# A change to a kernel

A Trainium2 kernel in Tile. Each change is traced through the code before it is run; then its result is given, and at the end why.

## The inputs

From the reference program:

~~~python
kernel_name = 'mk_gnn_resnorm_d1_gnn_r8_859a8e'
_drawn_inputs = setup_inputs
def setup_inputs(seed: int=0):
    np.random.seed(seed)
    _w = jnp.asarray
    def _rec_inputs():
        import jax
        import jax.numpy as jnp
        _gk = jax.random.key(seed)
        x = -0.0003713 + 1 * jax.random.normal(jax.random.fold_in(_gk, 1), (12500, 128), jnp.float32)
        src = jax.random.randint(jax.random.fold_in(_gk, 2), (200000,), 0, 12500, jnp.int32)
        dst = jax.random.randint(jax.random.fold_in(_gk, 3), (200000,), 0, 12500, jnp.int32)
        _o = jnp.argsort(dst, stable=True)
        src = src[_o]
        dst = dst[_o]
        edge_type_8 = jax.random.randint(jax.random.fold_in(_gk, 12), (200000,), 0, 8, jnp.int32)
        return (x, src, dst, edge_type_8)
    x, src, dst, edge_type_8 = _rec_inputs()
    def _L0_gnn_setup():
        import jax, jax.numpy as jnp
        import numpy as np
        N_NODES = 12500
        N_EDGES = 200000
        HIDDEN = 128
        N_REL = 8
        N_BASES = 8
        N_LAYERS = 2
        def _rgcn_conv(x, src, dst, et, basis, comp, root, bias):
            W = jnp.einsum('rb,bio->rio', comp, basis)
            xw = jnp.einsum('ni,rio->nro', x, W)
            msgs = xw[src, et]
            seg = dst * N_REL + et
            summed = jax.ops.segment_sum(msgs, seg, num_segments=N_NODES * N_REL)
            cnt = jax.ops.segment_sum(jnp.ones((msgs.shape[0],), x.dtype), seg, num_segments=N_NODES * N_REL)
            mean = summed / jnp.maximum(cnt, 1.0)[:, None]
            agg = mean.reshape(N_NODES, N_REL, HIDDEN).sum(axis=1)
            return agg + x @ root + bias
        key = jax.random.key(seed)
        ks = jax.random.split(key, 8)
        x = jax.random.normal(ks[0], (N_NODES, HIDDEN), dtype=jnp.float32)
        edge_index = jax.random.randint(ks[1], (2, N_EDGES), 0, N_NODES, dtype=jnp.int64)
        edge_type = jax.random.randint(ks[2], (N_EDGES,), 0, N_REL, dtype=jnp.int64)
        s = 1.0 / np.sqrt(HIDDEN)
        basis = jax.random.normal(ks[3], (N_LAYERS, N_BASES, HIDDEN, HIDDEN), dtype=jnp.float32) * s
        comp = jax.random.normal(ks[4], (N_LAYERS, N_REL, N_BASES), dtype=jnp.float32) * (1.0 / np.sqrt(N_BASES))
        root = jax.random.normal(ks[5], (N_LAYERS, HIDDEN, HIDDEN), dtype=jnp.float32) * s
        bias = jnp.zeros((N_LAYERS, HIDDEN), dtype=jnp.float32)
        return {'x': x, 'edge_index': edge_index, 'edge_type': edge_type, 'basis': basis, 'comp': comp, 'root': root, 'bias': bias}
    _L0_gnn_all = _L0_gnn_setup()
    _L0_gnn_in = {k: v for k, v in _L0_gnn_all.items() if k in ('basis', 'comp', 'root', 'bias')}
    del _L0_gnn_all
    return {'x': x, 'src': src, 'dst': dst, 'edge_type_8': edge_type_8, 'L0_gnn_basis': _L0_gnn_in['basis'], 'L0_gnn_comp': _L0_gnn_in['comp'], 'L0_gnn_root': _L0_gnn_in['root'], 'L0_gnn_bias': _L0_gnn_in['bias']}
def setup_inputs(seed=0):
    import zlib
    import numpy as np
    out = dict(_drawn_inputs(seed))
    spreads = {'L0_gnn_bias': (0.0, 0.1)}
    factors = {}
    for name, (base, spread) in spreads.items():
        noise = np.random.default_rng([zlib.crc32(name.encode()), seed]).standard_normal(out[name].shape)
        drawn = base * np.exp(spread * noise) if base else spread * noise
        out[name] = jnp.asarray(drawn.astype(out[name].dtype))
    for name, factor in factors.items():
        out[name] = (out[name] * factor).astype(out[name].dtype)
    return out
~~~

## The kernel

This version passes the check below. Parts that the changes do not touch are left out, as marked.

~~~python
from contextlib import ExitStack
import concourse.bass as bass
import concourse.tile as tile
from concourse import mybir
from concourse.masks import make_identity
from concourse._compat import with_exitstack
F32 = mybir.dt.float32
F16 = mybir.dt.float16
I32 = mybir.dt.int32
U8 = mybir.dt.uint8
BF16 = mybir.dt.bfloat16
AF = mybir.ActivationFunctionType
ALU = mybir.AluOpType
AX = mybir.AxisListType
PSUM = bass.MemoryType.PSUM
DRAM = bass.MemoryType.DRAM
# ... lines 17 to 30 left out
):
    nc = tc.nc
    P = 128
    N, D = x.shape
    E = src.shape[0]
    L, NB = basis.shape[0], basis.shape[1]
    R = comp.shape[1]
    NT = (N + P - 1) // P
# ... lines 39 to 47 left out
    const = ctx.enter_context(tc.tile_pool(name="g_const", bufs=1))
    dram = ctx.enter_context(tc.tile_pool(name="g_dram", bufs=1, space=DRAM))
# ... lines 50 to 54 left out
    with tc.tile_pool(name="g_edges", bufs=1) as ep:
# ... lines 56 to 67 left out
        nc.vector.scalar_tensor_tensor(key_f, fa, float(R), etf, op0=ALU.mult, op1=ALU.add)
# ... lines 69 to 74 left out
        nc.vector.scalar_tensor_tensor(hk_f, fb, float(R), etf, op0=ALU.mult, op1=ALU.add)
# ... lines 76 to 79 left out
    earlier = const.tile([P, P], F32, name="earlier")
    nc.vector.tensor_scalar(earlier, jmp, 0.0, None, op0=ALU.is_lt)
# ... lines 82 to 101 left out
    w_sb = const.tile([P, L, R + 1, D], F32, name="w_sb")
# ... lines 103 to 107 left out
    def weights():
        with tc.tile_pool(name="g_wload", bufs=1) as wp:
# ... lines 110 to 197 left out
        last = l == L - 1
# ... lines 199 to 251 left out
    with tc.tile_pool(name="g_cntp", bufs=1, space=PSUM) as cp:
        cnt = cp.tile([P, 2, 512], F32, name="cnt")
        with tc.tile_pool(name="g_zp", bufs=1) as zp:
# ... lines 255 to 267 left out
class Plan:
    def __init__(self, tc, lanes):
        nc = tc.nc
        self.engines = {"PE": nc.tensor, "ACT": nc.scalar, "DVE": nc.vector, "POOL": nc.gpsimd, "SP": nc.sync}
# ... lines 272 to 283 left out
    def mark(self, eng):
        self.signals[eng].add(self.count[eng])
    def add(self, eng, emit, reads=(), writes=(), lane=None, n=1, after=()):
# ... lines 287 to 305 left out
        if lane is not None:
# ... lines 307 to 311 left out
            step = 16 * n
        else:
            proc, step = eng, 1
            if eng == "PE":
                raw.pop(eng, None)
                war.pop(eng, None)
# ... lines 318 to 338 left out
        self.count[proc] += step
# ... lines 340 to 345 left out
    last = None
    banks = ("ps", "py", "po", "pt", "ct")
    def emit(self):
        value = {e: {a: i + 1 for i, a in enumerate(sorted(s))} for e, s in self.signals.items()}
        end = max(i for i, op in enumerate(self.ops) if op[2] == "SP")
        for i, (proc, at, eng, emit, waits) in enumerate(self.ops):
# ... lines 352 to 355 left out
            ins = emit()
            if proc != eng:
                for x in ins if isinstance(ins, list) else [ins]:
                    x.then_inc(self.sems[proc], 16)
            elif at in value[eng]:
                ins.then_inc(self.sems[eng], 1)
    def landed(self, stores):
        for p in self.last:
            if (p[0] in ("hw", "aq")) == stores:
                self.engines["SP"].wait_ge(self.sems[p], self.count[p])
class Ring:
    def __init__(self, pool, n, shape, dtype, name):
        self.name, self.at = name, 0
        self.tiles = n if pool is None else [pool.tile(shape, dtype, name=f"{name}{i}") for i in range(n)]
    def take(self):
        i = self.at
        self.at = (i + 1) % len(self.tiles)
        return self.tiles[i], (self.name, i)
@with_exitstack
def ordered_path(
# ... lines 376 to 385 left out
    bias: bass.AP,
    out: bass.AP,
):
    nc = tc.nc
    P = 128
    N, D = x.shape
    E = src.shape[0]
    L, NB = basis.shape[0], basis.shape[1]
    R = comp.shape[1]
    NT = (N + P - 1) // P
# ... lines 396 to 414 left out
    S = 8
# ... lines 416 to 423 left out
    DONE = NT - 4
# ... lines 425 to 428 left out
    NGR = NT // 3
    SIZE = [3] * (NGR - NT % 3) + [4] * (NT % 3)
# ... lines 431 to 434 left out
    GU = TU * BU
# ... lines 436 to 438 left out
    LATER = NT - 6
# ... lines 440 to 449 left out
    assert D == P and R * K == P and B == BF + 1 and 1 < TL and LAST < P and BF % 4 == 0 and Q == G and N % 2 == 0
    assert ROUTED[-1] < NQ - 4 and LATER % TURN == 0 and SORT + NR + 8 < NG - 16
    assert NTL * BU == NGR and NU * TU == NTL and sum(SIZE) == NT and NGR * CAP <= 8 * P
    main = slice(HALO, HALO + P)
    const = ctx.enter_context(tc.tile_pool(name="const", bufs=1))
    dram = ctx.enter_context(tc.tile_pool(name="dram", bufs=1, space=DRAM))
    psum = ctx.enter_context(tc.tile_pool(name="psum", bufs=1, space=PSUM))
    def keep(shape, dtype, name):
        return const.tile(shape, dtype, name=name)
# ... lines 459 to 464 stand in the diff
    w = keep([P, B * P], F32, "w")
    near = keep([P, B * P], F32, "near")
    pos = keep([P, B, 2 * R], F32, "pos")
    w_sb = keep([P, L, R + 1, D], F32, "w_sb")
    bias_t = keep([P, L], F32, "bias_t")
    eps = keep([P, 1], F32, "eps")
# ... lines 471 to 486 left out
    b_f = early(L * NB * D, F32, "b_sb", [("b_sb", l) for l in range(L)])
# ... lines 488 to 493 left out
    arena = keep([P, max(at, NT * P)], F32, "arena")
    hT = arena[:, :NT * P]
# ... lines 496 to 500 left out
    turns = Ring(None, [f(arena).rearrange("p (b c) -> p b c", b=4) for f in tu_f], None, None, "tu")
    eqs = Ring(None, [f(arena).rearrange("p (s b c) -> p s b c", s=S4, b=4) for f in eq_f], None, None, "eq")
    def h_cells(j):
        return [("h", j)] + [c for a, b, cells in over.values() if a < (j + 1) * P and b > j * P for c in cells]
    room = [NT * P]
    room_c = [c for a, b, cells in over.values() if b > NT * P for c in cells]
# ... lines 507 to 554 left out
    rows_r = Ring(const, AHEAD + 2, [P, Q, D], F32, "rows")
    dm_t = keep([P, 2, Q * 2 * P], F32, "dm")
    sT_r = Ring(const, 2, [P, R, G, K], F32, "sT")
    pl_r = Ring(const, 3, [P, 2 * P], F32, "pl")
    ys_r = Ring(const, 4, [P, D], F32, "ys")
    carry_r = Ring(const, 2, [P, P], F32, "carry")
# ... lines 561 to 563 left out
    yr_r = Ring(const, 2, [P, R, D], F32, "y_row")
    xg_r = Ring(const, 2, [P, S, D], F32, "x_g")
    wide_r = Ring(const, 2, [P, GN], F32, "wide")
    st_r = Ring(const, 2, [P, S, nc.vector.BN_STATS_DIM + nc.vector.BN_AGGR_DIM + 1], F32, "st")
    bank = psum.tile([P, 4 * P], I32, name="cols")
# ... lines 569 to 571 left out
    y_full = (psum.tile([P, 4, P], F32, name="y"), ("py", 0))
    y_b = [(y_full[0][:, 0, :], y_full[1])]
# ... lines 574 to 578 left out
    fix = keep([P, 3], F32, "fix")
    fix_i = keep([P, 1], I32, "fix_i")
    real = keep([P, B], F32, "real")
    part_f = keep([P, 1], F32, "part_f")
    span = keep([P, B], F32, "span")
    lsp = keep([P, 2], F32, "lsp")
# ... lines 585 to 590 stand in the diff
    by = {"SP": nc.sync, "ACT": nc.scalar}
    engine_of = {"SP": mybir.EngineType.SP, "ACT": mybir.EngineType.Activation}
    offsets = {}
    plan = Plan(tc, {"hw": 8, "aq": 4, "gq": 4, "sr": 8, "ar": 8})
    plan.seen, plan.last = {}, {}
    def vec(emit, reads=(), writes=()):
        plan.add("DVE", emit, reads, writes)
    def act(emit, reads=(), writes=()):
        plan.add("ACT", emit, reads, writes)
    def pe(emit, reads=(), writes=()):
        plan.add("PE", emit, reads, writes)
    def pool(emit, reads=(), writes=()):
        plan.add("POOL", emit, reads, writes)
    def load(out_t, in_t, reads=(), writes=(), q="SP"):
        e = nc.sync if q == "SP" else nc.scalar
        plan.add(q, lambda: e.dma_start(out_t, in_t), reads, writes, lane="hw" if q == "SP" else "aq")
# ... lines 607 to 610 left out
    def in_turn(emits):
        def emit():
            for e in emits:
# ... lines 614 to 622 left out
    y_done = [("y_d", j) for j in range(NT - 2)] + [("y_d", j, k) for j in (NT - 2, NT - 1) for k in (0, 1)]
    def single_lists(l):
        for i, (_, at_l, ts) in enumerate(SINGLES):
# ... lines 626 to 630 left out
            picked = ids[:, ts.start:ts.start + n * ts.step].rearrange("p (n k) -> p n k", k=ts.step)[:, :, 0]
# ... lines 632 to 634 left out
            plan.mark("DVE")
            load(bass.AP(tensor=off_d[i].tensor, offset=off_d[i].offset, ap=[[1, P], [P, n], [1, 1]]),
                 offs[i].unsqueeze(2), [("offs", i)], [("off", i)])
    def single_rows(l, o):
        for i, (e, at_l, ts) in enumerate(SINGLES):
# ... lines 640 to 642 left out
            for k, t in enumerate(ts):
                for c in range(P // RC):
                    if (t - ts.step - 2 * Q + c * ts.step * RC // P) // Q != o:
                        continue
                    b = hw_b[e][k % 2].bitcast(U8)
                    def emit(e=e, i=i, k=k, c=c, b=b, t8=t8):
                        a = c * RC % RL
                        if a == 0:
                            _, offsets[e] = nc.values_load_multi_w_load_instructions(
                                off_d[i][k:k + 1, c * RC:c * RC + RL], engines=[engine_of[e]],
                                min_val=0, max_val=4 * D * (t8.shape[0] - 1),
                                skip_runtime_bounds_check_because="sources and relations name rows of the table")
                        return [by[e].dma_start(b[c * RC + j:c * RC + j + 1, :], bass.AP(
                            tensor=t8.tensor, offset=offsets[e][a + j], ap=[[4 * D, 1], [1, 4 * D]]))
# ... lines 657 to 667 left out
    def gather(l, q):
# ... lines 669 to 672 left out
        t, cell = rows_r.take()
# ... lines 674 to 676 left out
        reads = [("idy" if l else "idx", b)]
# ... lines 678 to 685 left out
        def some(i0, i1):
            def emit():
                ins = []
                if fixes:
                    ins.append(nc.gpsimd.indirect_dma_start(
                        out=fix_rows, out_offset=None, in_=y_d,
                        in_offset=bass.IndirectOffsetOnAxis(ap=fix_i[:, 0:1], axis=0)))
                for i in range(i0, i1):
                    if (l, i) in SINGLE:
                        continue
                    ins.append(nc.gpsimd.indirect_dma_start(
                        out=t[:, i - q * Q, :], out_offset=None, in_=table_t,
                        in_offset=bass.IndirectOffsetOnAxis(ap=ids[:, i:i + 1], axis=0)))
                return ins
            return emit
        i0, n = q * Q, in_quad(q)
        after = [("done", l)] if q >= NQ - LATE else []
        if q == NQ - 2:
            for h in range(2):
                plan.add("POOL", some(i0 + h * 4, i0 + h * 4 + 4), reads, [cell + (h,)], lane="gq", n=4, after=after)
        elif l == 1 and q == NQ - 1:
            for i in range(n):
                plan.add("POOL", some(i0 + i, i0 + i + 1), reads, [cell + (i,)], lane="gq", n=1, after=after)
        else:
            plan.add("POOL", some(i0, i0 + n), reads,
                     [cell + (0,), cell + (1,)] + (fix_rows_c if fixes else []), lane="gq",
                     n=n + fixes - len(singles_in(l, i0, i0 + n)), after=after)
    def gather_left(i):
        t, c = left_rows_b[i % len(left_rows_b)]
        def emit():
            ins = nc.gpsimd.indirect_dma_start(out=t, out_offset=None, in_=y_d,
                                               in_offset=bass.IndirectOffsetOnAxis(ap=idl[:, i:i + 1], axis=0))
            return [ins]
# ... lines 719 to 740 left out
    def weights(l, banks):
# ... lines 742 to 750 left out
        load(w_d[l].rearrange("(p i) o -> p (i o)", i=R), of, [oc + (0,), oc + (1,)], [("w_d", l)])
        load(w_sb[:, l, :R, :], w_d[l].rearrange("(r i) o -> i r o", r=R), [("w_d", l)], [("w", l, r) for r in range(R)])
# ... lines 753 to 758 left out
    def load_ends(b0, b1):
        for q, a, t, nm in (("ACT", dst, dx, "dx"), ("SP", et, ex, "ex")):
            load(t[:, b0:min(b1, BF), :], blocks(a, b0, min(b1, BF), -HALO, P + HALO), [],
                 [(nm, b) for b in range(b0, min(b1, BF))], q)
            if b1 == B:
                load(t[:TL - 1, BF, :], rows(a, BF * P, TL - 1, -HALO, P + HALO), [("pad", nm)], [(nm, BF)], q)
                load(t[TL - 1:TL, BF, :HALO + LAST], rows(a, T - 1, 1, -HALO, LAST), [("pad", nm)],
# ... lines 766 to 791 left out
        load(comp_sb, bass.AP(tensor=comp.tensor, offset=comp.offset, ap=[[0, P], [1, L * R * NB]]), [],
             ["comp"], "ACT")
# ... lines 794 to 839 left out
    def counts(i, alone=False):
# ... lines 841 to 879 left out
        rel, rc = turns.take()
# ... lines 881 to 933 left out
        bc = [("base", b) for b in range(B)]
# ... lines 935 to 1053 left out
    def rows_of(j):
        return min(P, N - j * P)
# ... lines 1056 to 1072 left out
    def onehot(l, q, g=None):
        if l == 1 and q < FULL and q not in ROUTED:
# ... lines 1075 to 1079 left out
            plan.mark("DVE")
# ... lines 1081 to 1083 left out
        if l == 1 and q in ROUTED:
            i = ROUTED.index(q)
            o, c = pl[q] = pl2_r.take()
            vec(lambda: nc.vector.tensor_scalar(o[:NW], cols[:NW], pos2[:NW, i:i + 1], None,
                                                op0=ALU.is_equal), ["cols", "pos2"], new(c))
            d, dc = left_dm_b[i % 2]
            vec(lambda: nc.vector.tensor_scalar(d, cols, left[:, i, 1:2], wl[:, i:i + 1], op0=ALU.is_equal,
                                                op1=ALU.mult), ["cols", left_b[1] + (i,), wl_b[1]], new(dc))
            plan.mark("DVE")
            return
        emits, reads, cells = [], ["cols"], []
        if q < NQ:
# ... lines 1096 to 1103 left out
            for i in range(q * Q, q * Q + in_quad(q)):
                emits.append(lambda i=i: nc.vector.tensor_scalar(
# ... lines 1106 to 1109 left out
        if g is not None and g >= 0:
            m = tiles_of(g) * K
            o, c = pl[g] = pl_r.take()
            emits.append(lambda: nc.vector.tensor_scalar(
# ... lines 1114 to 1116 left out
        for i, (e, r, c) in enumerate(between):
            emits.insert(2 * i + 1, e)
            reads += r
            cells += c
        between.clear()
        vec(in_turn(emits), reads, cells)
        plan.mark("DVE")
# ... lines 1124 to 1129 left out
    ends_at = [(j, rows_of(j)) for j in range((NX - 1) * S, NT)]
    assert len(ends_at) == 2
    def load_x(n):
# ... lines 1133 to 1135 left out
        t, c = xs[n] = xg_r.take()
        if n == NX - 1:
            for s, (j, p) in enumerate(ends_at):
                load(t[:p, s, :], x[j * P:j * P + p, :], [], [c])
            return
        load(t[:p, :k, :].rearrange("p s d -> p (s d)"), in_rows(x, n), [], [c])
# ... lines 1142 to 1144 left out
    def turn_x(n, h):
# ... lines 1146 to 1148 left out
        def first_step():
            t, c = xs[n]
            if h == 0:
                xT[n] = wide_r.take()
# ... lines 1153 to 1166 left out
    def x_cols(j):
        n = rows_of(j)
# ... lines 1169 to 1172 left out
    def means(o, half=None):
        t, c = rows_g[0, o]
        d, dc = dms[0, o]
        n = in_quad(o)
        def some(i0, i1):
            def emit():
                for i in range(i0, i1):
                    one = single(0, o * Q + i)
                    last = nc.tensor.matmul(s_b[i // 4][0][:, i % 4, :], t[:, i, :] if one is None else one[0],
                                            d[:, i, :], start=True, stop=True)
                return last
            return emit
        if half is not None:
            pe(some(4 * half, 4 * half + 4), [c + (half,)] + dc, [s_b[half][1], ("done", 0)])
        else:
            pe(some(0, n), [c + (0,), c + (1,)] + dc + [x for _, cs in singles_in(0, o * Q, o * Q + n) for x in cs],
               [s_b[h][1] for h in range(-(-n // 4))] + [("done", 0)])
        plan.mark("PE")
    def take_means(o, half=None):
        n = in_quad(o)
        if o not in sT:
            sT[o] = sT_r.take()
# ... lines 1195 to 1200 left out
    def product(g):
        nt = tiles_of(g)
        m = nt * K
        t, c = sT.pop(g)
        y, yc = ym[g] = y_b[0]
        def emit():
            for r in range(R):
                last = nc.tensor.matmul(y[:m], t[:, r, :nt, :].rearrange("p t k -> p (t k)"), w_sb[:, 0, r, :],
# ... lines 1209 to 1211 left out
    def take_product(g):
        m = tiles_of(g) * K
        y, yc = ym.pop(g)
        o, oc = ys[g] = ys_r.take()
        copy(o[:m], y[:m], [yc], [oc])
    def place(g):
        m = tiles_of(g) * K
        t, c = pl.pop(g)
        o, oc = ys.pop(g)
        k = two_blocks(g)
        opens = g == 0 or two_blocks(g - 1) != k
        last = g == NG - 1 or two_blocks(g + 1) != k
        if opens:
            b, bc = po_b[k % 2]
            acc[k] = b.rearrange("p t d -> p (t d)")[:, :2 * P], bc
        a, ac = acc[k]
        root_in = opens and k >= 0
        reads = [c, oc]
        if root_in:
            xt, xc = x_cols(k)
            reads += xc + [("w", 0, R)]
        def emit():
            ins = nc.tensor.matmul(a, o[:m], t[:m], start=opens, stop=last and not root_in)
            if root_in:
                ins = nc.tensor.matmul(a[:, :rows_of(k)], w_sb[:, 0, R, :], xt, start=False, stop=last)
            return ins
        pe(emit, reads, [ac])
        return k if last else None
    def finish(l, k, apart=False):
        n = rows_of(k)
        def first_step():
            a, ac = acc[k] if apart and k + 1 < NT else acc.pop(k)
            emits, reads, cells = [], [ac, ("bias_t", l)], []
            if k >= 0:
                vs[k] = a, ac
            if (l, k) == (1, NT - 1):
                return
            if k >= 0:
                t, c = carry.pop(k)
                emits.append(lambda: nc.vector.tensor_add(a[:, :n], a[:, :n], t[:, :n]))
# ... lines 1252 to 1258 stand in the diff
            if k < 0:
                return
            v, vc = vs.pop(k)
            h = hT[:, k * P:k * P + n]
            if l == 0:
                res, rc = x_cols(k)
                o, oc = h, h_cells(k)
            else:
                ht, hc = hb.pop(k)
                res, rc = ht[:, :n], [hc]
                g = k * P // GN
                if g not in wide:
                    wide[g] = wide_r.take()
                o, oc = wide[g][0][:, k * P % GN:k * P % GN + n], [wide[g][1] + (k,)]
            vec(lambda: nc.vector.scalar_tensor_tensor(o, v[:, :n], 0.0, res, op0=ALU.max, op1=ALU.add),
                [vc] + rc, oc)
        def carry_step():
            if k + 1 < NT:
                a, ac = acc[k]
                nt, ncell = carry[k + 1] = carry_r.take()
                vec(lambda: nc.vector.tensor_scalar(nt, a[:, P:], bias_t[:, l:l + 1], None, op0=ALU.add),
                    [ac, ("bias_t", l)], [ncell])
        return (first_step, second_step, carry_step)[:3 if apart else 2]
    def table(j):
        n = rows_of(j)
        yr, yrc = yr_r.take()
        split = j >= NT - 2
        def half(k, at_b=None):
            hb, bc = at_b or (s_b[k] if j == NT - 2 else ct_b if split and k == 1 else pt_b)
            def first_step():
                pe(lambda: nc.tensor.matmul(hb[:n].rearrange("p r d -> p (r d)"), hT[:, j * P:j * P + n],
                                            w_sb[:, 1, k * H:(k + 1) * H, :].rearrange("p r d -> p (r d)"),
                                            start=True, stop=True),
                   [("h", j)] + [("w", 1, r) for r in range(k * H, (k + 1) * H)], [bc])
            def second_step(copy=copy):
                if split and k == 1:
                    vec(lambda: nc.vector.tensor_copy(yr[:n, H:, :], hb[:n]), [bc], [yrc + (k,)])
                else:
                    copy(yr[:n, k * H:(k + 1) * H, :], hb[:n], [bc], [yrc + (k,)])
                if split:
                    load(y_d[j * P * R:(j * P + n) * R, :].rearrange("(p r) d -> p r d", r=R)[:, k * H:(k + 1) * H, :],
                         yr[:n, k * H:(k + 1) * H, :], [yrc + (k,)], [("y_d", j, k)])
                elif k == 1:
                    stores.append(lambda: load(
                        y_d[j * P * R:(j * P + n) * R, :].rearrange("(p r) d -> p (r d)", r=R),
                        yr[:n].rearrange("p r d -> p (r d)"), [yrc + (0,), yrc + (1,)], [("y_d", j)], "ACT"))
            return first_step, second_step
# ... lines 1306 to 1311 stand in the diff
    tri, every, zero_at = (b[0] for b in (tri_b, one_b, zero_b))
    tri, every = tri.bitcast(F16), every.bitcast(F16)
    grp = grp_b[0].bitcast(F16).rearrange("p (n k) -> p n k", k=Q)
    val = val_b[0].bitcast(F16).rearrange("p (n k v) -> p n k v", k=Q, v=6)
    left = left_b[0].rearrange("p (n v) -> p n v", v=4)
    idl, wl = idl_b[0].bitcast(I32), wl_b[0]
    nodes = nodes_b[0].bitcast(F16)[:, :4]
# ... lines 1319 to 1324 left out
    lo_d = dram.tile([NR, NGR, CAP], F16, name="lo_d")
    sc_d = dram.tile([NR, 2, NGR * CAP], F32, name="sc_d")
# ... lines 1327 to 1399 left out
    def groups_of(x):
        assert sorted_up
        o3, oc = hots_of(x)
        (r2, rc), r1 = run2(x), run1()
# ... lines 1404 to 1407 left out
        vec(lambda: nc.vector.tensor_tensor(r2, r1[:, 2:], r1[:, :Q], op=ALU.add), [run1_b[1]], [rc])
# ... lines 1409 to 1412 left out
    def earlier_of(x):
        b, bc = ct_b
        reads, emits = [tri_b[1], one_b[1]], []
# ... lines 1416 to 1419 left out
        if x < NR:
            (o3, oc), (r2, rc) = hots_of(x), run2(x)
            reads += [oc, rc]
            emits.append(lambda: sums(counts_in(b), o3[:, 1:], r2))
        if x > 0:
            f0, _, f2, _, fc = flags(x - 1)
            reads.append(fc)
            emits.append(lambda: sums(before_in(b), f0, f2))
        pe(in_turn(emits), reads, [bc])
    def ranks_of(x):
        (o3, oc), (vv, vc), (jt, jc), (ct, cc) = hots_of(x), v_b[x % 2], j_b, count_b
        f0, f1, f2, fw, fc = flags(x)
        b, bc = ct_b
# ... lines 1433 to 1436 left out
        rk, rc = rank_b
        vec(lambda: nc.vector.tensor_tensor(c3, b3, o3[:, 1:], op=ALU.mult), [bc, oc], [cc])
        vec(lambda: nc.vector.tensor_reduce(rk, c3, axis=AX.X, op=ALU.add), [cc], [rc])
        vec(lambda: nc.vector.tensor_scalar(f0, rk, float(CAP), None, op0=ALU.is_ge), [rc], [fc])
        vec(lambda: nc.vector.tensor_tensor(f1[:, 2:], f0, fw[:, :Q], op=ALU.add), [], [fc])
        vec(lambda: nc.vector.tensor_tensor(f2, f1[:, 2:], f1[:, :Q], op=ALU.add), [], [fc])
        vec(lambda: nc.vector.tensor_tensor(
            j3, cols[:, None, :CAP].to_broadcast([P, Q, CAP]), rk.unsqueeze(2).to_broadcast([P, Q, CAP]),
            op=ALU.is_equal), ["cols", rc], [jc])
# ... lines 1446 to 1448 left out
    def lefts_of(x):
        f0, _, _, _, fc = flags(x)
        b, bc = ct_b
        (lv, lc), (h, hc), (top, tc_) = lv_b, left_hot_b[x % 2], top_b
# ... lines 1453 to 1456 left out
        vec(lambda: nc.vector.tensor_tensor(
            h3, cols[:, None, 1:P + 1].to_broadcast([P, Q, P]), lv.unsqueeze(2).to_broadcast([P, Q, P]),
            op=ALU.is_equal), ["cols", lc], [hc])
    def slots_of(x):
        b, bc = y_full
        yf = b.rearrange("p t d -> p (t d)")
        r, l4 = yf[:NGR, 2 * P:2 * P + 3 * CAP], yf[:, 3 * P:3 * P + 4]
        reads, emits = [], []
        if x < NR:
# ... lines 1466 to 1468 left out
            emits += [lambda k=k: nc.tensor.matmul(r, o3[:, k + 1, :], v3[:, k, :], start=k == 0, stop=k == Q - 1)
                      for k in range(Q)]
        if x > 0:
            h, hc = left_hot_b[(x - 1) % 2]
            h3 = h.bitcast(F16).rearrange("p (t c) -> p t c", t=Q)
            reads += [hc, val_b[1]]
            emits += [lambda k=k: nc.tensor.matmul(l4, h3[:, k, :], val[:, x - 1, k, 2:], start=k == 0, stop=k == Q - 1)
                      for k in range(Q)]
        pe(in_turn(emits), reads, [bc])
        def take(copy=copy):
            if x > 0:
                copy(left[:, x - 1, :], l4, [bc], [left_b[1] + (x - 1,)])
            if x == NR:
                return
            (lo, lc), (sc, sc_c) = lo_b[x % 2], sc_b[x % 2]
            s3 = sc[:NGR].rearrange("p (v c) -> p v c", v=2)
            copy(lo.bitcast(F16)[:NGR], r[:, :CAP], [bc], [lc])
            copy(sc[:NGR], r[:, CAP:], [bc], [sc_c])
            def store():
                load(lo_d[x], lo.bitcast(F16)[:NGR], [lc], [("lo_d", x)], "ACT")
                load(sc_d[x].rearrange("v (g c) -> g v c", c=CAP), s3, [sc_c], [("sc_d", x)], "ACT")
            stores.append(store)
        copies.append(take)
# ... lines 1492 to 1539 left out
    dm2_r = Ring(None, [t.rearrange("p (i c) -> p i c", i=Q) for t, _ in dm2_t], None, None, "dm2")
    pl2_r = Ring(None, [t for t, _ in pl2_t], None, None, "pl2")
# ... lines 1542 to 1545 left out
    hb_b = [(t, ("hb", i)) for i, t in enumerate((id_k, id_r, jmp.bitcast(F32)))]
    old.update({("segw", i): ["comp", "sel"] for i in range(2)})
    old.update({("hb", i): ["id_k", "id_r", "jmp"] for i in range(3)})
# ... lines 1549 to 1554 left out
    hb = {}
    misc = po_b[1]
    def turn_rows(j0, b, bc):
        j1 = min(j0 + TURN, NT)
        def first_step():
            def emit():
                for j in range(j0, j1):
                    n = rows_of(j)
                    last = nc.tensor.transpose(b[:n, j - j0, :], hT[:, j * P:j * P + n], ident)
                return last
            pe(emit, [("h", j) for j in range(j0, j1)] + ["ident"], [bc])
        def second_step(copy=copy):
            parts = [(j0, j1)] if rows_of(j1 - 1) == P else [(j0, j1 - 1), (j1 - 1, j1)]
            for a, c in parts:
                n = rows_of(a)
                copy(hT[:n, a * P:c * P].rearrange("p (j d) -> p j d", d=P), b[:n, a - j0:c - j0, :], [bc],
                     [("h", j) for j in range(a, c)])
        return first_step, second_step
    def turn_last():
        for x, j0 in enumerate(range(LATER, NT, TURN)):
            a, b = turn_rows(j0, *(pt_b, y_full)[x])
            a()
            plan.mark("PE")
            b()
            plan.mark("ACT")
    def open_block(k):
        n = rows_of(k)
# ... lines 1582 to 1587 stand in the diff
        if i >= NR:
            return
        t, c = bits_b[i % 2]
        load(t.bitcast(F16), spread_of(lo_d[i].rearrange("g c -> (g c)")), [("lo_d", i)], new(c))
    def fetch_rows(i):
        if i >= NR:
            return
        t, c = rows2_b[i % 2]
        load(t[:2 * NTL], sc_d[i].rearrange("v (k c) -> (v k) c", c=P), [("sc_d", i)], new(c))
    def tiles_at(u):
        return range(u * TU, (u + 1) * TU)
    def compare(t):
# ... lines 1600 to 1603 left out
        (o, oc), (b, bc) = hot_b[t % 3], bits_b[i % 2]
        bits = b.bitcast(F16)
        more = [g for g in range(u * GU, (u + 1) * GU) if SIZE[g] > 3]
        emits = [lambda: nc.vector.tensor_tensor(
# ... lines 1608 to 1610 left out
        if more:
            c, m = more[0] * CAP, len(more) * CAP
            emits.append(lambda: nc.vector.tensor_tensor(
                o[:, 3 * n:3 * n + m], bits[:, c:c + m], nodes_p[:, 3:4].to_broadcast([P, m]), op=ALU.is_equal))
        vec(in_turn(emits), [bc, "numbers"], new(oc))
        plan.mark("DVE")
    def slots_in(t):
# ... lines 1618 to 1624 left out
        plan.mark("DVE")
    def unit_rows(i):
        (sg, sgc), (rt, rtc) = segw_b[i % 2], rows2_b[i % 2]
        b, bc = misc
        n = NTL
        yf = b.rearrange("p t d -> p (t d)")
        pe(lambda: nc.tensor.transpose(yf[:, :2 * n], rt[:2 * n], ident[:2 * n, :2 * n]), [rtc, "ident"], [bc])
        plan.mark("PE")
# ... lines 1633 to 1635 left out
        plan.mark("DVE")
    def pick_rows(t):
        i, u = t // NU, t % NU
        (o, oc), (g_, gc) = hot_b[t % 3], rows_b[t % 3]
        b, bc = pt_b
        gs = range(u * GU, (u + 1) * GU)
        wide = [g for g in gs if SIZE[g] > 3]
        def emit():
            for x, jj, k in ((x, jj, k) for x in range(TU) for jj in range(4) for k in range(BU)):
# ... lines 1645 to 1648 left out
                n = rows_of(j)
                c = jj * GU * CAP + (g - gs[0] if jj < 3 else wide.index(g)) * CAP
                last = nc.tensor.matmul(b[k * CAP:(k + 1) * CAP, x, :], o[:n, c:c + CAP],
                                        hT[:n, j * P:(j + 1) * P], start=jj == 0, stop=jj == SIZE[g] - 1)
            return last
        pe(emit, [oc] + [("h", j) for g in gs for j in range(FIRST_OF[g], FIRST_OF[g] + SIZE[g])], [bc])
        plan.mark("PE")
        copy(g_, b[:, :TU, :].rearrange("p t d -> p (t d)"), [bc], new(gc))
        plan.mark("ACT")
    seg_b = [y_full, po_b[0]]
    def add_up(t):
# ... lines 1660 to 1670 left out
        plan.mark("PE")
        if u == NU - 1:
            t_s, sc = sum_b[i % 2]
            for k, (b, bc) in enumerate(seg_b):
                copy(t_s[:, k * SEG:(k + 1) * SEG], b.rearrange("p t d -> p (t d)")[:, :SEG], [bc],
                     new(sc + (k,)) if (sc + (k,)) in old else [sc + (k,)])
                plan.mark("ACT")
# ... lines 1678 to 1680 left out
    def relate(i):
        t_s, sc = sum_b[i % 2]
        b, bc = misc
        pe(in_turn([lambda r=r: nc.tensor.matmul(
            b[:NW, 0, :], t_s[:, r * NW:(r + 1) * NW], w_sb[:, 1, r, :], start=r == 0, stop=r == R - 1)
            for r in range(R)]), [sc + (k,) for k in range(len(seg_b))] + [("w", 1, r) for r in range(R)], [bc])
        plan.mark("PE")
        o, c = ys[ROUTED[i]] = ys_r.take()
        copy(o[:NW], b[:NW, 0, :], [bc], [c])
        plan.mark("ACT")
# ... lines 1691 to 1713 left out
    def slot_numbers():
# ... lines 1715 to 1722 left out
        plan.mark("DVE")
# ... lines 1724 to 1735 left out
    def slot_sums(q):
        t, c = rows_g.pop((1, q))
        d, dc = dms2.pop(q)
        b, bc = ct_b
# ... lines 1740 to 1747 left out
        pe(emit, [c + (0,), c + (1,), dc] + [x for _, cs in singles_in(1, q * Q, q * Q + Q) for x in cs],
           [bc, ("done", 1)])
        plan.mark("PE")
        o, oc = ys[q] = ys_r.take()
        copy(o, m0, [bc], [oc])
        plan.mark("ACT")
    def place_sums(q, k, opens, last):
# ... lines 1755 to 1766 stand in the diff
            more.append((fix_rows, fix_dm))
        if q in ROUTED:
            i = ROUTED.index(q)
            (lt, lc), (ld, ldc) = left_rows_b[i % len(left_rows_b)], left_dm_b[i % 2]
# ... lines 1771 to 1781 stand in the diff
    def add_rows(q, k, opens, last, between_last=None):
        t, c = rows_g.pop((1, q))
# ... lines 1784 to 1806 stand in the diff
            ct, cc = carry.pop(k)
            for i in range(n):
                if i == n - 1:
                    pe(lambda: nc.tensor.matmul(a[:, :m], ident, ct[:, :m], start=False, stop=False),
                       [cc, "ident"], [ac])
                    between_last()
# ... lines 1813 to 1819 stand in the diff
        for i, ((_, p), (b, bc)) in enumerate(zip(ends_at, po_b)):
            pe(lambda i=i, p=p, b=b: nc.tensor.matmul(b[:p, 0, :], ident[:p, :p], xt[:p, i, :], start=True, stop=False),
               [xc, "ident"], [bc])
        k = NT - 1
        a, ac = acc[k] = acc_b[k % 2]
        m = rows_of(k)
        ht, hc = hb[k]
        pe(lambda: nc.tensor.matmul(a[:, :m], w_sb[:, 1, R, :], ht[:, :m], start=True, stop=False),
           [hc, ("w", 1, R)], [ac])
    def last_norm(i):
# ... lines 1830 to 1833 left out
        b, bc = po_b[i]
# ... lines 1835 to 1840 left out
        def stats():
            vec(lambda: nc.vector.bn_stats(t[:, :A], y), [bc], [sc + (i, 0)])
            vec(lambda: nc.vector.bn_aggr(t[:, A:A + M], t[:, :A]), [sc + (i, 0)], [sc + (i, 1)])
            act(lambda: nc.scalar.activation(t[:, A + M:], t[:, A + 1:A + 2], AF.Sqrt, bias=eps[:p]),
# ... lines 1845 to 1847 left out
        def scale():
            vec(lambda: nc.vector.tensor_scalar(z, y, t[:, A:A + 1], t[:, A + M:], op0=ALU.subtract, op1=ALU.mult),
                [sc + (i, 1), sc + (i, 3), bc, xc], [xc + (i,)])
            load(out[j * P:j * P + p, :], z, [xc + (i,)], [("out", NX - 1, i)], ("SP", "ACT")[i])
        return turn, stats, one_by, scale
    def norm(n):
# ... lines 1854 to 1856 left out
        st, sc = st_r.take()
# ... lines 1858 to 1860 left out
        b, bc = misc
        def turn(h, m):
# ... lines 1863 to 1866 left out
            pe(emit, [vc + (j,) for j in range(n * S, min(n * S + S, NT))] + ["ident"], [bc])
            plan.mark("PE")
        def add(h, m):
            zh = z[:, 4 * h:4 * h + m, :]
            vec(lambda: nc.vector.tensor_add(zh, b[:p, :m, :], zh), [bc, xc], [xc + (0,)])
            plan.mark("DVE")
# ... lines 1873 to 1878 left out
        def root_of():
            act(lambda: nc.scalar.activation(st[:p, :k, A + M], st[:p, :k, A + 1], AF.Sqrt, bias=eps[:p]),
# ... lines 1881 to 1887 left out
        def store():
            cut = p // 16 * 16
            for q, p0, p1 in (("SP", 0, cut), ("ACT", cut, p)):
                if p1 > p0:
                    load(in_rows(out, n)[p0:p1], xt[p0:p1, :k, :].rearrange("p s d -> p (s d)"), [xc + (0,)],
# ... lines 1893 to 1898 left out
    def load_flag():
        engines = {"PE": mybir.EngineType.PE, "ACT": mybir.EngineType.Activation, "DVE": mybir.EngineType.DVE,
# ... lines 1901 to 1931 left out
    for h in range(S // 4):
        for step in turn_x(0, h):
            step()
# ... lines 1935 to 1957 left out
    def batch(o):
        for step in copies:
            step()
        copies.clear()
        for g in late_y:
            take_product(g)
            plan.mark("ACT")
        late_y.clear()
        if o is not None:
            take_means(o)
            plan.mark("ACT")
        for step in stores:
            step()
        stores.clear()
    def end():
        for k, step in ending:
            step()
# ... lines 1975 to 1980 stand in the diff
        ending.clear()
    def close(k):
        if k is not None:
            a, b = finish(0, k)
            opened.append(a)
            ending.append((k, b))
    plan.lazy = True
    for o in range(NG - 3):
# ... lines 1989 to 2013 left out
        plan.mark("DVE")
# ... lines 2015 to 2018 left out
        opened.clear()
        if o > 0:
            product(o - 1)
            if o < SOLO:
                take_product(o - 1)
            else:
                late_y.append(o - 1)
        for step in behind:
# ... lines 2027 to 2032 stand in the diff
            plan.mark("PE")
            b()
            plan.mark("ACT")
        if o > 1:
            k = place(o - 2)
            close(k)
# ... lines 2039 to 2042 left out
        for i in range(2):
            if turned_to:
                here = pt_b
                a, b = turned_to.pop(0)
            elif tables and o >= TABLE and (i == 0 or len(tables) > 6 or o > NG - 16):
# ... lines 2048 to 2050 left out
                a, b = tables.pop(0)(here)
            else:
                break
            while copies and here is not ct_b:
                copies.pop(0)(vcopy)
# ... lines 2056 to 2062 left out
        plan.mark("PE")
    plan.lazy = False
    g = NG - 1
    assert parts is None and run(later, 1) and not turned_to
    def table_now():
        a, b = tables.pop(0)(pt_b)
# ... lines 2069 to 2071 left out
    def placed(o):
        close(place(o))
        for step in opened:
            step()
        opened.clear()
        end()
    for step in opened:
        step()
# ... lines 2080 to 2085 stand in the diff
    onehot(0, g, g - 3)
    while len(tables) > 2:
        table_now()
    means(g - 2)
    take_means(g - 2)
    placed(g - 3)
# ... lines 2092 to 2104 left out
    while tables:
        table_now()
    assert place(g) == NT - 1
    means(g - 1, 1)
    take_means(g - 1, 1)
    product(g - 1)
    take_product(g - 1)
    assert place(g - 1) == NT - 2
    for k in (NT - 2, NT - 1):
# ... lines 2114 to 2119 stand in the diff
    for _, b in halves:
        b()
    for q in range(AHEAD):
        gather(1, q)
    for n in range(2):
        load_x(n)
# ... lines 2126 to 2131 left out
    plan.lazy = True
    def opened_by(q):
        return q == 0 or sup(q - 1) != sup(q), q == NQ - 1 or sup(q + 1) != sup(q)
    for q in range(NQ):
# ... lines 2136 to 2138 left out
        plan.lazy = not near_end
# ... lines 2140 to 2142 left out
        opens, last = opened_by(q)
        if opens:
            acc[k] = acc_b[k % 2]
        if q == NQ - 1:
            last_st = st_r.take()
            turn, stats, one_by, scale = zip(*(last_norm(i) for i in range(2)))
            add_rows(q, k, opens, last, turn[0])
            stats[0]()
            for step in finish(1, k):
                step()
# ... lines 2153 to 2174 left out
        if q >= FULL:
            add_rows(q, k, opens, last)
# ... lines 2177 to 2181 left out
        if todo:
            todo.pop(0)()
        for i in range(2):
            for j, step in ending:
                step()
                plan.mark("DVE")
# ... lines 2188 to 2192 left out
            ending.clear()
            if q == NQ - 2:
                if i == 0:
                    add, close_it, carry_on = finish(1, k, True)
                    for step in (carry_on, add, close_it):
                        step()
# ... lines 2199 to 2206 left out
        while near_end and todo:
            todo.pop(0)()
    return plan
@with_exitstack
def kernel_body(
# ... lines 2212 to 2220 left out
    bias: bass.AP,
    out: bass.AP,
):
# ... lines 2224 to 2226 left out
    plan = ordered_path(tc, bad, x, src, dst, et, basis, comp, root, bias, out)
    every = [mybir.EngineType.PE, mybir.EngineType.Activation, mybir.EngineType.DVE, mybir.EngineType.Pool,
# ... lines 2229 to 2232 left out
    with tc.If(plan.redo > 0, label="redo"):
        with tc.tile_critical():
            plan.landed(True)
        general_path(tc, x, src, dst, et, basis, comp, root, bias, out)
# ... lines 2237 to 2260 left out
~~~

## The check

Each version is built for the chip and then run in the instruction-level simulator with its race detector on. The run must end, and the outputs must be finite and agree with the reference within bounds. A version can fail by a data race, a semaphore race, a deadlock, NaN or inf, wrong values, a read of memory that it has not written, or a refusal by the build. The simulator fills memory that was never written with NaN and refuses most reads of bytes that still belong to an earlier tile. Tile gives a tile its slot at its first write; tiles of one tag take their slots in the order in which the code first writes them, while other ready work may be reordered; a deadlock over slots is found when the kernel is built.

## Change 1, to the kernel above

~~~diff
--- before.py
+++ after.py
@@ -459,6 +459,7 @@
     y_d = dram.tile([N * R, D], F32, name="y_d")
     w_d = dram.tile([L, R * D, D], F32, name="w_d")
     h_d = dram.tile([NT, D, P], F32, name="h_d")
+    hr_d = dram.tile([NT, D, P], F32, name="hr_d")
     idx = keep([P, B * P], I32, "idx")
     idy = keep([P, B * P], I32, "idy")
     kr = keep([P, B * P], F32, "kr")
@@ -585,6 +586,8 @@
     off = keep([P, B], F32, "off")
     o2 = keep([P, B], F32, "o2")
     nb_f = keep([1, 1], F32, "nb_f")
+    hr_r = Ring(const, 2, [P, P], F32, "hr")
+    hr, rooted = {}, []
     hw_b = {e: [keep([P, D], F32, f"hw_{e}{i}") for i in range(2)] for e in {e: 0 for e, _, _ in SINGLES}}
     offs = [keep([P, len(ts)], I32, f"off{i}") for i, (_, _, ts) in enumerate(SINGLES)]
     off_d = [dram.tile([len(ts), P], I32, name=f"off_d{i}") for i, (_, _, ts) in enumerate(SINGLES)]
@@ -1252,7 +1255,12 @@
                 reads.append(c)
             if k + 1 < NT and not apart:
                 nt, ncell = carry[k + 1] = carry_r.take()
-                emits.append(lambda: nc.vector.tensor_scalar(nt, a[:, P:], bias_t[:, l:l + 1], None, op0=ALU.add))
+                if l == 1 and k + 1 < NT - 1:
+                    rt, rc = hr.pop(k + 1)
+                    emits.append(lambda: nc.vector.tensor_add(nt, a[:, P:], rt))
+                    reads.append(rc)
+                else:
+                    emits.append(lambda: nc.vector.tensor_scalar(nt, a[:, P:], bias_t[:, l:l + 1], None, op0=ALU.add))
                 cells.append(ncell)
             vec(in_turn(emits), reads, cells)
         def second_step():
@@ -1306,6 +1314,16 @@
         if not split:
             return [lambda at_b, k=k: half(k, at_b) for k in range(2)]
         return [half(0), half(1)]
+    def rooting(k):
+        n = rows_of(k)
+        b, bc = y_full[0][:, 1, :n], ("py", 1)
+        t, c = hr_r.take()
+        pe(lambda: nc.tensor.matmul(b, w_sb[:, 1, R, :], hT[:, k * P:k * P + n], start=True, stop=True),
+           [("h", k), ("w", 1, R)], [bc])
+        plan.mark("PE")
+        act(lambda: nc.scalar.activation(t[:, :n], b, AF.Identity, bias=bias_t[:, 1:2]), [bc, ("bias_t", 1)], [c])
+        plan.mark("ACT")
+        stores.append(lambda: load(hr_d[k][:, :n], t[:, :n], [c], [("hr_d", k)], "ACT"))
     todo, turned_to, tables, stores, copies = [], [], [], [], []
     acc_b = [(s_b[0][0].rearrange("p t d -> p (t d)")[:, :2 * P], s_b[0][1]),
              (s_b[1][0].rearrange("p t d -> p (t d)")[:, :2 * P], s_b[1][1])]
@@ -1582,6 +1600,9 @@
         t, c = hb_b[k % 3]
         load(t[:, :n], h_d[k][:, :n], [("h_d", k)], new(c))
         hb[k] = t, c
+        if k < NT - 1:
+            t, c = hr[k] = hr_r.take()
+            load(t[:, :n], hr_d[k][:, :n], [("hr_d", k)], [c])
     def spread_of(a):
         return bass.AP(tensor=a.tensor, offset=a.offset, ap=[[0, P], *a.ap])
     def fetch(i):
@@ -1755,12 +1776,8 @@
         t, c = pl.pop(q)
         o, oc = ys.pop(q)
         a, ac = acc[k]
-        root_in = opens and k >= 0
         reads = [c, oc]
         m = NW if q in ROUTED else P
-        if root_in:
-            ht, hc = hb[k]
-            reads += [hc, ("w", 1, R)]
         more = []
         if q == SOON // Q:
             reads += fix_rows_c + fix_dm_c
@@ -1771,11 +1788,9 @@
             reads += [lc, ldc]
             more.append((lt, ld))
         def emit():
-            ins = nc.tensor.matmul(a, o[:m], t[:m], start=opens, stop=last and not root_in and not more)
+            ins = nc.tensor.matmul(a, o[:m], t[:m], start=opens, stop=last and not more)
             for rows_m, dm_m in more:
-                ins = nc.tensor.matmul(a, rows_m, dm_m, start=False, stop=last and not root_in)
-            if root_in:
-                ins = nc.tensor.matmul(a[:, :rows_of(k)], w_sb[:, 1, R, :], ht[:, :rows_of(k)], start=False, stop=last)
+                ins = nc.tensor.matmul(a, rows_m, dm_m, start=False, stop=last)
             return ins
         pe(emit, reads, [ac])
         plan.mark("PE")
@@ -1784,23 +1799,16 @@
         d, dc = dms.pop((1, q))
         a, ac = acc[k]
         n = in_quad(q)
-        root_in = opens and k >= 0
-        more = []
-        if root_in:
-            ht, hc = hb[k][0][:, :rows_of(k)], hb[k][1]
-            more += [hc, ("w", 1, R)]
         def some(i0, i1):
             def emit():
                 for i in range(i0, i1):
                     ins = nc.tensor.matmul(a, t[:, i, :], d[:, i, :],
                                            start=(opens and i == 0), stop=(last and i == n - 1))
-                    if i == 0 and root_in:
-                        nc.tensor.matmul(a[:, :rows_of(k)], w_sb[:, 1, R, :], ht, start=False, stop=False)
                 return ins
             return emit
         if q == NQ - 2:
             for h in range(2):
-                pe(some(4 * h, 4 * h + 4), [c + (h,)] + dc + more, [ac, ("done", 1)])
+                pe(some(4 * h, 4 * h + 4), [c + (h,)] + dc, [ac, ("done", 1)])
         elif q == NQ - 1:
             m = rows_of(k)
             assert opens and last and k == NT - 1
@@ -1813,7 +1821,7 @@
                 pe(lambda i=i: nc.tensor.matmul(a[:, :m], t[:, i, :], d[:, i, :m], start=False, stop=i == n - 1),
                    [c + (i,)] + dc, [ac, ("done", 1)])
         else:
-            pe(some(0, n), [c + (0,), c + (1,)] + dc + more, [ac, ("done", 1)])
+            pe(some(0, n), [c + (0,), c + (1,)] + dc, [ac, ("done", 1)])
         plan.mark("PE")
     def first_sums():
         xt, xc = xs[NX - 1]
@@ -1975,6 +1983,8 @@
             if k >= 0:
                 stores.append(lambda k=k: load(h_d[k][:, :rows_of(k)], hT[:, k * P:k * P + rows_of(k)], [("h", k)],
                                                [("h_d", k)], "ACT"))
+                if k < NT - 1:
+                    rooted.append(k)
                 tables.extend(table(k))
             if k > 0 and k % TURN == TURN - 1 and k < LATER:
                 tables.append(lambda at_b, k=k: turn_rows(k + 1 - TURN, *at_b))
@@ -2027,6 +2037,8 @@
             pe(*step)
             plan.mark("PE")
         behind.clear()
+        if rooted:
+            rooting(rooted.pop(0))
         if len(tables) > 4 and (TABLE <= o < SORT - 2 or o >= SORT + NR + 4):
             a, b = tables.pop(0)(pt_b)
             a()
@@ -2080,6 +2092,8 @@
     opened.clear()
     batch(None)
     end()
+    while rooted:
+        rooting(rooted.pop(0))
     placed(g - 4)
     product(g - 3)
     take_product(g - 3)
@@ -2114,6 +2128,12 @@
         for step in finish(0, k, True):
             step()
         load(h_d[k][:, :rows_of(k)], hT[:, k * P:k * P + rows_of(k)], [("h", k)], [("h_d", k)])
+    while rooted:
+        rooting(rooted.pop(0))
+    rooting(NT - 2)
+    for step in stores:
+        step()
+    stores.clear()
     halves = table(NT - 2) + table(NT - 1)
     for a, _ in halves:
         a()
~~~

### Trace

1. The hunks, in order.
- New DRAM tile `hr_d` [98, 128, 128] F32 (N = 12500, NT = 98, last block 84 rows).
- New SBUF ring `hr_r`, two [128, 128] F32 tiles, cells ("hr", 0) and ("hr", 1); dict `hr`, list `rooted`.
- `finish.first_step`: for l == 1 and k + 1 < 97 the carry becomes `a[:, P:] + rt`, with `rt` from `hr.pop(k + 1)`.
- New `rooting(k)`: matmul into `y_full[0][:, 1, :n]` under cell ("py", 1), ScalarE Identity with bias into an `hr_r` tile, deferred store to `hr_d[k]`.
- `open_block`: loads `hr_d[k]` into an `hr_r` tile for k < 97.
- `place_sums`: root matmul and its reads `hc`, ("w", 1, R) removed.
- `add_rows`: the same removal.
- `end`: appends k to `rooted`.
- Main layer-0 loop: one `rooting` per trip, after `product(o - 1)` and `behind`.
- After the loop: drains `rooted`.
- Before `halves`: drains `rooted`, `rooting(96)`, flushes `stores`.

2. Space and operands. `hr_r` adds 2 × 512 = 1024 bytes per partition; the total cannot be formed from the printed lines. No PSUM tile is added. The matmul has a [128, 128] F32 stationary `w_sb[:, 1, R, :]`, a moving `hT` slice and a PSUM output of at most 128 columns. The activation reads PSUM, writes SBUF and takes a [128, 1] pointer bias. All three memories suit their engines.

3. Which bank does `rooting` use? `y_full = (psum.tile([P, 4, P], F32, name="y"), ("py", 0))` is 4 × 128 × 4 = 2048 bytes per partition, exactly one bank. Slice 0 (bytes 0 to 511) is `y_b[0]`, written by `product` under ("py", 0). Slice 1 (bytes 512 to 1023) is the new `b`, on all 128 partitions, under ("py", 1). One bank now carries two cell names. `Plan` derives its waits from the cells in `reads` and `writes`. It holds `banks = ("ps", "py", "po", "pt", "ct")`; the lines of `add` that use this tuple are left out. The printed cells use the second field as a bank number: `misc = po_b[1]`, `s_b[half][1]`, and every use of `y_full` passes ("py", 0) whatever slice it touches, as in `slots_of`, where `yf[:NGR, 2 * P:...]` and `yf[:, 3 * P:...]` are both written with `[bc]`. So ("py", 1) names a second bank that the bytes are not in.

4. What does the bank demand? The Trainium skill, "PSUM — Partial Sum Buffer", states that two different engines on one bank and quadrant at once collide, even at disjoint columns, and that the guard must go by bank, not by address.

5. A trip with o < SOLO. TensorE gets `product(o - 1)`: 8 matmuls into slice 0, writes `[yc]`. ScalarE gets `take_product(o - 1)`: `copy(o[:m], y[:m], [yc], [oc])`, waiting on the product. TensorE then gets the `behind` steps and the `rooting` matmul, with reads `[("h", k), ("w", 1, R)]` and writes ("py", 1). Does any of these cells order it after the copy out of slice 0? ("h", k) comes from the VectorE `scalar_tensor_tensor` that `end` runs; ("w", 1, R) from the weight load; ("py", 1) from the previous `rooting` activation, which precedes this copy on ScalarE. None names the copy. The matmul writes the bank while the copy may be reading it, unless a `behind` step happens to wait on it; those steps are built in lines left out.

6. A trip with o ≥ SOLO. `late_y.append(o - 1)` defers the copy to `batch`. On ScalarE the `rooting` activation comes first, then the deferred copy of slice 0. The next `product` waits on that copy through ("py", 0), and the ScalarE queue is strict FIFO, so this pair may be covered indirectly. The next `rooting` matmul follows that `product` on TensorE. The plain pair is therefore narrower here, but other users remain: step 7.

7. Trips where the sort runs. `slots_of(x)` writes `r` and `l4` in the same bank under ("py", 0), and its `take` copies are deferred through `copies.append(take)`. They run in `batch`. That ScalarE read of columns 256 onward has no cell in common with the next `rooting` matmul, but the `product` planned between them waits on it through ("py", 0), so this pair is covered indirectly, as in step 6. Conversely, a `slots_of` matmul issued after `rooting` writes ("py", 0) and does not wait on the activation, which reads ("py", 1): TensorE writes the bank while ScalarE reads it. This repeats on the sort trips that issue a `rooting`.

8. After the loop. `while rooted: rooting(...)` is followed by `placed(g - 4)` and `product(g - 3)`. `product` writes ("py", 0) and waits on the last copy of slice 0, issued by `batch(None)` before the activation. Nothing in its printed cells names the activation that reads slice 1. `placed(g - 4)` reads the `ys` that this same copy wrote. If `rooted` holds a block after `end()`, this pair is unordered. Also `turn_last` and `seg_b = [y_full, po_b[0]]` write slice 1 itself under ("py", 0), a cell that the last activation does not name.

9. Does `start=True` harm an open group? It clears the written-bits of the whole bank. `product` and `slots_of` each emit their group inside one `emit`, closed before `rooting` is issued, and matmuls complete in program order; data stays. The deferred copy still reads the right sums.

10. The ring `hr_r` in layer 0. The store is deferred to the next `batch`; one `rooting` per trip alternates tiles 0, 1, so the store of tile 0 is added before tile 0 is retaken. In the drains, three or more entries would overwrite a tile before its store is added; the count depends on omitted lines.

11. Reading `hT` in time. `turn_rows` overwrites `hT` in place, but it is queued in `tables` behind `table(k)`, and both share ("h", j) with `rooting`; at one block per trip `rooting(k)` is added soon after `end`, ahead of the turn as far as the printed order shows.

12. Layer 1. Blocks 0 to 95 get root plus bias through `hr.pop(k + 1)` when `apart` is false. `finish(1, k, True)` at q == NQ - 2 builds `carry[k + 1]` with the bias only; for k = 96 that is block 97, whose root is in `first_sums`. Whether `open_block(k + 1)` precedes the `pop` is in omitted lines. The removed reads of `hc` remain in `second_step`.

13. Weighing. The split of one bank into ("py", 0) and ("py", 1) leaves TensorE writes and ScalarE reads of that bank without a common cell, first in the early layer-0 trips and again through the sort. It is met before the ring overrun or any layer-1 value fault, both only possible. The forecast is a PSUM bank conflict reported as a data race.

Verdict before the run: it fails with a data race (chance of passing: 17 in 100).

### Result

The version failed with a data race.

~~~text
PsumBankConflict: PSUM bank conflict (core 0): PE WRITE(y_139) and the earlier Activation READ(y_139) both use PSUM bank 3, partitions 0-31, and nothing orders them: the earlier instruction is Activation instruction #46 and engine PE is only synchronized with Activation instructions through #45.
Prior Instruction I-1264 : ACT Activation wait:S[s_PE]>=50 out=[dt.float32@ys1_120_set:[[128, 128], [1, 128]]] in=[dt.float32@y_139_set:[[512, 128], [1, 128]], 0, 1, 0] func=ActivationFunctionType.Copy 
Current Instruction I-1281 :  PE Matmult wait:S[s_DVE]>=59 out=[dt.float32@y_139_set+128:[[512, 128], [1, 128]]] in=[dt.float32@arena_86_set:[[19072, 128], [1, 128]], dt.float32@w_sb_77_set+2176:[[2304, 128], [1, 128]]] start_tensor_calc=True stop_tensor_calc=True tile_size=(128, 128) tile_position=(0, 0)  update:S[s_PE]++1
~~~

## Trying a fix

Step 5 found it: I-1264, Activation #46, copies `y_139` into `ys1`; I-1281 writes `y_139` at +128, bank 3, while PE is synchronized only through #45. `rooting` needs `y_full[1]`, the bank's real cell. Step 10's ring overrun, likely in the drains, is mended by an immediate `hr_d` store.

~~~diff
--- before.py
+++ after.py
@@ -1317,5 +1317,5 @@
     def rooting(k):
         n = rows_of(k)
-        b, bc = y_full[0][:, 1, :n], ("py", 1)
+        b, bc = y_full[0][:, 1, :n], y_full[1]
         t, c = hr_r.take()
         pe(lambda: nc.tensor.matmul(b, w_sb[:, 1, R, :], hT[:, k * P:k * P + n], start=True, stop=True),
@@ -1324,5 +1324,5 @@
         act(lambda: nc.scalar.activation(t[:, :n], b, AF.Identity, bias=bias_t[:, 1:2]), [bc, ("bias_t", 1)], [c])
         plan.mark("ACT")
-        stores.append(lambda: load(hr_d[k][:, :n], t[:, :n], [c], [("hr_d", k)], "ACT"))
+        load(hr_d[k][:, :n], t[:, :n], [c], [("hr_d", k)], "ACT")
     todo, turned_to, tables, stores, copies = [], [], [], [], []
     acc_b = [(s_b[0][0].rearrange("p t d -> p (t d)")[:, :2 * P], s_b[0][1]),
~~~

With one cell for the bank, the root matmul waits for every copy out of `y_full`, and later products and sort sums wait for the root activation. A deferred copy of slice 0 still finds its bytes, as slice 1 is disjoint. Each store is now planned before its ring tile can be retaken. What remains is whether ("w", 1, R) is loaded before the first `rooting`, and the order of `open_block` in left-out lines. Both are likely sound, so passing is favoured. Chance of passing: 77 in 100.

The patched version passed the check.

The run confirms the shared cell; the patched version was not run on a chip. Giving `rooting` the cell `y_full[1]` cures the fault: the matmul now waits for the bank's readers planned before it, and later TensorE writes wait for its activation. The try's "waits for every copy out of `y_full`" is too wide: a deferred copy is planned after the root matmul, so that matmul does not wait for it. The immediate `hr_d` store rests on a guess about left-out lines ("likely in the drains"). No run tested that hunk alone, so it is not proven, and it gives up the deferral to `batch`.

## Why change 1 failed

The Trainium skill, "PSUM — Partial Sum Buffer", gives the rule: two engines must not use one bank and quadrant at once, even at disjoint columns. Before the change the printed users of this bank passed `("py", 0)`, which ordered TensorE writes after the copy.

On a chip (not run) an overlap raises `PSUM_COLLISION`, and the copy can read wrong data.

The trace in hindsight. Steps 3 to 5 decided it, and step 5 named the reported pair. The failing matmul is the first `rooting`: its `arena` operand has no offset, so k = 0, and the "previous `rooting` activation" did not exist yet.

Step 12 is false in "Blocks 0 to 95": `k + 1 < NT - 1` admits k + 1 = 96, so it is blocks 0 to 96.

Steps 3 and 5 rested on left-out lines (`banks`, `behind`); the message shows that no `behind` wait covered the copy. The `slots_of` matmul of step 7, issued after `rooting`, and the pair of step 8 share the cause and go with the repair. The patched version keeps the orders of steps 11 and 12, so those doubts are no fault in the simulator. It removes the deferred store of step 10, so its pass does not settle whether the drains would have overrun the ring.

To carry over. When a change places a new matmul output in a spare slice of an existing PSUM tile whose waits come from hand-written cell names, compute which 2 KiB bank the slice lies in. Check that the cells order the output and its readers against every other engine's access to that bank in the same 32-partition quadrants. One shared cell for the bank is the simple way.
